# A change to a kernel

A Trainium2 kernel in Tile. Each change is traced through the code before it is run; then its result is given, and at the end why.

## The inputs

The reference program's inputs, by name, type and shape:

~~~text
L0_attn_x: float32 [1, 2048, 512]
L0_attn_ln1_g: float32 [512]
L0_attn_ln1_b: float32 [512]
L0_attn_ln2_g: float32 [512]
L0_attn_ln2_b: float32 [512]
L0_attn_tm_g: float32 [512]
L0_attn_tm_b: float32 [512]
L0_attn_time_decay: float32 [512]
L0_attn_time_first: float32 [512]
L0_attn_Wk: float32 [512, 512]
L0_attn_Wv: float32 [512, 512]
L0_attn_Wr: float32 [512, 512]
L0_attn_Wo: float32 [512, 512]
L0_attn_bo: float32 [512]
L0_attn_cm_g: float32 [512]
L0_attn_cm_b: float32 [512]
L0_attn_Wck: float32 [512, 2048]
L0_attn_Wcv: float32 [2048, 512]
L0_attn_Wcr: float32 [512, 512]
L0_ffn_gate_w: float32 [512, 32]
L0_ffn_e_bias: float32 [32]
L0_ffn_Wu: float32 [32, 512, 256]
L0_ffn_Wd: float32 [32, 256, 512]
L0_ffn_Wsu: float32 [512, 1024]
L0_ffn_Wsd: float32 [1024, 512]
~~~

## The kernel

This version passes the check below. Parts that the changes do not touch are left out, as marked.

~~~python
from contextlib import ExitStack, nullcontext
import concourse.bass as bass
import concourse.tile as tile
from concourse import mybir
from concourse._compat import with_exitstack
from concourse.masks import make_identity
F32 = mybir.dt.float32
F32R = mybir.dt.float32r
F16 = mybir.dt.float16
I32 = mybir.dt.int32
U32 = mybir.dt.uint32
AF = mybir.ActivationFunctionType
ALU = mybir.AluOpType
AX = mybir.AxisListType
PSUM = bass.MemoryType.PSUM
DRAM = bass.MemoryType.DRAM
P = 128
T = 2048
H = 512
NT = T // P
NG = T // 512
HC = H // P
NE = 32
NI = 256
TOPK = 4
NP_MAX = (T * TOPK - NE * (P + 1)) // (2 * P) + NE
NS_MAX = NE
NP_STATIC = 27
NS_STATIC = 27
NB = 2 * NP_MAX + NS_MAX
N_NEAR = 2
EXP_ZERO = -110.0
def run(gen):
    for _ in gen:
        pass
def chain(*gens):
    for gen in gens:
        yield from gen
def weave(main, n_main, side, n_side):
    done = 0
    for k, _ in enumerate(main):
        while done < (k + 1) * n_side / n_main:
            if next(side, "end") == "end":
# ... lines 44 to 49 stand in the diff
    const = ctx.enter_context(tc.tile_pool(name="const", bufs=1))
    dram = ctx.enter_context(tc.tile_pool(name="dram", bufs=1, space=DRAM))
    ps = ctx.enter_context(tc.tile_pool(name="ps", bufs=4, space=PSUM))
    apool = ctx.enter_context(tc.tile_pool(name="apool", bufs=1))
    def wk(name):
        return ps.tile([P, 512], F32, tag="wk", name=name)
    def acc(name):
        return ps.tile([P, 512], F32, tag="acc", name=name)
    def mm3(o, lhs, rhs, start, stop):
        nc.tensor.matmul(o, lhs[0], rhs[0], start=start, stop=False)
        nc.tensor.matmul(o, lhs[0], rhs[1], start=False, stop=False)
        nc.tensor.matmul(o, lhs[1], rhs[0], start=False, stop=stop)
    def lo_of(o, x, hi):
        nc.vector.tensor_tensor(o, x, hi.bitcast(F32), ALU.subtract)
    ident = const.tile([P, P], F32, name="ident")
    make_identity(nc, ident)
    ones = const.tile([P, P], F32, name="ones")
    nc.gpsimd.memset(ones, 1.0)
    mhalf = const.tile([P, 4], F32, name="mhalf")
    nc.gpsimd.memset(mhalf, -0.5)
    dist_i = const.tile([P, NT], I32, name="dist_i")
    nc.gpsimd.iota(dist_i, pattern=[[-P, NT]], base=T - 1, channel_multiplier=-1)
    dist = const.tile([P, NT], F32, name="dist")
    nc.vector.tensor_copy(dist, dist_i)
    def column(name, src):
        t = const.tile([P, HC], F32, name=name)
        with nc.allow_non_contiguous_dma(reason="a vector by partition"):
            nc.scalar.dma_start(t, src.rearrange("(c p) -> p c", p=P))
        return t
    def row(pool, name, src, n=H):
# ... lines 80 to 82 left out
    h_d = dram.tile([T, H], F32, name="h_d")
    y_d = dram.tile([NB * P, H], F32, name="y_d")
    A = [apool.tile([P, H], F32, name=f"A{i}") for i in range(NT)]
    rs0 = const.tile([P, NT], F32, name="rs0")
    nb0 = const.tile([P, NT], F32, name="nb0")
    def rstd(pool, var, eps, name):
        n = var.shape[1]
        ve = pool.tile([P, n], F32, tag="ve", name=f"ve_{name}")
        nc.vector.tensor_scalar_add(ve, var, eps)
        r = pool.tile([P, n], F32, tag="rstd", name=f"rstd_{name}")
        nc.gpsimd.tensor_tensor(r, ve, mhalf[:, :n], ALU.pow)
        return r
    def neg_mul(o, m, r):
        nc.vector.scalar_tensor_tensor(o, m, -1.0, r, ALU.mult, ALU.mult)
    def stats(pool, mv, x):
        st = pool.tile([P, 6], F32, tag="st", name="st")
        nc.vector.bn_stats(st, x)
        nc.vector.bn_aggr(mv, st)
    rt = ctx.enter_context(tc.tile_pool(name="rt", bufs=1))
    oh = [rt.tile([P, 4, TOPK, NE], F16, name=f"oh{g}") for g in range(NG)]
    wj = [rt.tile([P, 4, TOPK], F32, name=f"wj{g}") for g in range(NG)]
    mask = rt.tile([P, NT, NE], F16, name="mask")
    slot_i = rt.tile([P, NT * TOPK], I32, name="slot_i")
# ... lines 106 to 111 stand in the diff
    sm = p2ctx.enter_context(tc.tile_pool(name="sm", bufs=2))
    def load_x(i, tag="xt", bufs=5):
        xt = p2.tile([P, H], F32, tag=tag, name=f"{tag}{i}", bufs=bufs)
        nc.sync.dma_start(xt, a["attn_x"][0, i * P : (i + 1) * P, :])
# ... lines 116 to 122 stand in the diff
                yield
        mean, var = mv[:, :n, 0], mv[:, :n, 1]
        r = rstd(sm, var, 1e-5, f"a{key}")
        if save is not None:
            nc.vector.tensor_copy(rs0[:, save], r)
            neg_mul(nb0[:, save], mean, r)
        v1 = sm.tile([P, n], F32, tag="v1", name=f"v1_{key}")
        nc.vector.tensor_tensor(v1, var, r, ALU.mult)
        nc.vector.tensor_tensor(v1, v1, r, ALU.mult)
        r1 = rstd(sm, v1, 1e-12, f"b{key}")
# ... lines 133 to 139 stand in the diff
            nc.vector.scalar_tensor_tensor(x1, x1, s1[:, t : t + 1], B1, ALU.mult, ALU.add)
            stats(sm, mv2[:, t, :], x1)
            n2s.append(x1)
            yield
        r2 = rstd(sm, mv2[:, :n, 1], 1e-12, f"c{key}")
        nb2 = sm.tile([P, n], F32, tag="nb2", name=f"nb2_{key}")
        neg_mul(nb2, mv2[:, :n, 0], r2)
        for t in range(n):
            nc.scalar.activation(
# ... lines 149 to 184 stand in the diff
        EB = row(w2, "EB", a["ffn_e_bias"], NE)
        cg = column("cg", a["attn_cm_g"])
# ... lines 187 to 236 stand in the diff
        def prep_a(g, xts):
            n2s = []
            yield from ln_steps(xts, n2s, g, slice(4 * g, 4 * g + 4))
            mix = []
            for c in range(HC):
                pt = wk(f"ptm{g}_{c}")
                for t in range(4):
                    nc.tensor.transpose(
                        pt[:, t * P : (t + 1) * P], n2s[t][:, c * P : (c + 1) * P], ident)
                cs = slice(c, c + 1)
                u = p2.tile([P, 513], F32, tag="tsc", name=f"u{g}_{c}", bufs=3)
                nc.scalar.activation(u[:, 1:512], pt[:, 0:511], AF.Identity, bias=b2[:, cs], scale=k1[:, cs])
                if g == 0:
                    nc.gpsimd.tensor_copy(u[:, 0:1], k0[:, cs])
                else:
                    nc.scalar.activation(u[:, 0:1], prevn[c], AF.Identity, bias=b2[:, cs], scale=k1[:, cs])
                last = const.tile([P, 1], F32, tag=f"lastn{c}", name=f"lastn{g}_{c}", bufs=2)
                nc.scalar.copy(last, pt[:, 511:512])
                prevn[c] = last
                nc.vector.scalar_tensor_tensor(u[:, 0:512], pt, k2[:, cs], u[:, 0:512], ALU.mult, ALU.add)
                mix.append(split(u[:, 0:512], f"m{g}_{c}"))
                yield
            for t in range(4):
                s = slice(t * P, (t + 1) * P)
                pr = wk(f"pr{g}_{t}")
                for c in range(HC):
                    mm3(pr, (mix[c][0][:, s], mix[c][1][:, s]), (wr[0][:, c, :], wr[1][:, c, :]),
                        c == 0, c == HC - 1)
# ... lines 265 to 271 stand in the diff
                xt = load_x(i)
                h0 = p2.tile([P, 513], F32, tag="tsc", name=f"h0_{i}", bufs=3)[:, :H]
                nc.scalar.activation(h0, xt, AF.Identity, bias=nb0[:, i : i + 1], scale=rs0[:, i : i + 1])
                nc.vector.tensor_tensor(A[i], A[i], W2, ALU.mult)
                x2 = p2.tile([P, H], F32, tag="nat", name=f"x2_{i}", bufs=8)
                nc.vector.tensor_tensor(x2, A[i], h0, ALU.add)
                stats(sm, mv[:, t, :], x2)
                nc.gpsimd.tensor_tensor(A[i], x2, xt, ALU.add)
# ... lines 280 to 286 stand in the diff
                nc.vector.scalar_tensor_tensor(x3, x3, r3[:, t : t + 1], B3, ALU.mult, ALU.add)
                stats(sm, mv4[:, t, :], x3)
                yield
            r4 = rstd(sm, mv4[:, :, 1], 1e-12, f"e{g}")
            nb4 = sm.tile([P, 4], F32, tag="nb4", name=f"nb4_{g}")
            neg_mul(nb4, mv4[:, :, 0], r4)
            for t in range(4):
                nc.scalar.activation(x3s[t], x3s[t], AF.Identity,
                                     bias=nb4[:, t : t + 1], scale=r4[:, t : t + 1])
            yield
            xc = []
            for c in range(HC):
                pt = wk(f"ptc{g}_{c}")
# ... lines 300 to 302 left out
                x = p2.tile([P, 513], F32, tag="tsc", name=f"xcf{g}_{c}", bufs=3)
                nc.scalar.activation(
                    x[:, 1:513], pt, AF.Identity, bias=cb[:, c : c + 1], scale=cg[:, c : c + 1])
                last = const.tile([P, 1], F32, tag=f"lastc{c}", name=f"lastc{g}_{c}", bufs=2)
                nc.gpsimd.tensor_copy(last, x[:, 512:513])
                if g == 0:
                    nc.gpsimd.memset(x[:, 0:1], 0.0)
                else:
                    nc.gpsimd.tensor_copy(x[:, 0:1], prevc[c])
                prevc[c] = last
                xc.append(split(x, f"c{g}_{c}"))
# ... lines 314 to 363 stand in the diff
                    raw[:, 0, :].rearrange("p (c n) -> p c n", c=HC),
                    w_up[:, s].rearrange("(c p) n -> p c n", p=P))
            if ic >= 0:
                nc.sync.dma_start(raw[:, 1, :], w_down[ic * P : (ic + 1) * P, :])
            u = slice(0 if ic + 1 < n_ic else 1, 2 if ic >= 0 else 1)
            nc.scalar.copy(hi[:, u, :], raw[:, u, :])
            lo_of(lo[:, u, :], raw[:, u, :], hi[:, u, :])
            ws[ic] = hi, lo
        def up(ic):
            hi, lo = ws[ic - 1]
            pk = wk(f"{name}pk{ic}")
            for c in range(HC):
# ... lines 376 to 387 stand in the diff
            hi, lo = ws.pop(ic)
            kh, kl = ks.pop(ic)
            for t in range(4):
                q = slice(t * P, (t + 1) * P)
                mm3(accs[t], (kh[:, q], kl[:, q]), (hi[:, 1, :], lo[:, 1, :]), ic == 0, ic == n_ic - 1)
        load(-1)
        load(0)
        up(0)
        for ic in range(n_ic):
            if ic + 1 < n_ic:
                up(ic + 1)
# ... lines 399 to 405 stand in the diff
                            compare_op=ALU.is_gt, fill=0.0)
    iota_e = w2.tile([P, NE], F32, name="iota_e")
    ie_i = w2.tile([P, NE], I32, name="ie_i")
    nc.gpsimd.iota(ie_i, pattern=[[1, NE]], base=0, channel_multiplier=0)
    nc.vector.tensor_copy(iota_e, ie_i)
    def cmix(g):
        xc = xcs.pop(g)
        rcs = []
        for t in range(4):
            s = slice(1 + t * P, 1 + (t + 1) * P)
            pr = wk(f"prc{g}_{t}")
            for c in range(HC):
                mm3(pr, (xc[c][0][:, s], xc[c][1][:, s]), (wcr[0][:, c, :], wcr[1][:, c, :]),
                    c == 0, c == HC - 1)
            rc = p2.tile([P, H], F32, tag="rc", name=f"rc{g}_{t}", bufs=4)
            nc.scalar.activation(rc, pr, AF.Sigmoid)
            rcs.append(rc)
# ... lines 423 to 436 stand in the diff
        nb5 = sm.tile([P, 4], F32, tag="nb5", name=f"nb5_{g}")
        neg_mul(nb5, mv[:, :, 0], r5)
        yield
        hs = []
        for t in range(4):
            i = 4 * g + t
            h = p2.tile([P, H], F32, tag="nat", name=f"hn{i}", bufs=8)
# ... lines 444 to 448 left out
        for c in range(HC):
            pt = wk(f"ptg{g}_{c}")
            for t in range(4):
                nc.tensor.transpose(pt[:, t * P : (t + 1) * P], hs[t][:, c * P : (c + 1) * P], ident)
            hT = p2.tile([P, 513], F32, tag="tsc", name=f"hT{g}_{c}", bufs=3)
# ... lines 454 to 456 left out
        lg = p2.tile([P, 513], F32, tag="tsc", name=f"lg{g}", bufs=3)[:NE, :H]
# ... lines 458 to 510 left out
        pr = p2.tile([P, H], F32, tag="nat", name=f"rpr{g}", bufs=8).rearrange("p (t j e) -> p t j e", t=4, j=TOPK)
# ... lines 512 to 516 left out
        V.tensor_scalar(sw, sw, 1e-20, None, ALU.add)
        V.reciprocal(sw, sw)
        V.tensor_scalar(sw, sw, 2.5, None, ALU.mult)
        V.tensor_tensor(wj[g], wj[g], sw.unsqueeze(2).to_broadcast([P, 4, TOPK]), ALU.mult)
        with nc.allow_low_precision(reason="zeros and ones"):
            V.tensor_reduce(mask[:, 4 * g : 4 * g + 4, :], oht.rearrange("p t j e -> p t e j"), AX.X, ALU.add)
# ... lines 523 to 558 stand in the diff
    nc.gpsimd.affine_select(before, before, pattern=[[1, P]], base=0, channel_multiplier=-1,
                            compare_op=ALU.is_gt, fill=0.0)
    ones16 = rp.tile([P, P], F16, name="ones16")
    nc.gpsimd.memset(ones16, 1.0)
    tmp_i = rp.tile([P, P], I32, name="tmp_i")
    iota_q = rp.tile([P, P], F16, name="iota_q")
# ... lines 565 to 567 left out
    nc.gpsimd.iota(tok_ii, pattern=[[P, NT]], base=0, channel_multiplier=1)
    tokf = rp.tile([P, NT], F32, name="tokf")
    nc.vector.tensor_copy(tokf, tok_ii)
    k_i = rp.tile([P, NT], I32, name="k_i")
    nc.gpsimd.iota(k_i, pattern=[[P, NT]], base=0, channel_multiplier=0)
    kf = rp.tile([P, NT], F32, name="kf")
# ... lines 574 to 592 stand in the diff
        nps = rp.tile([P, 2, NE], F32, name="nps")
        V.tensor_reduce(nps[:, 1, :], ge, AX.X, ALU.add)
        V.tensor_reduce(nps[:, 0, :], ge.rearrange("p e (k o) -> p e k o", o=2)[:, :, :, 1], AX.X, ALU.add)
        V.scalar_tensor_tensor(nps[:, 1, :], nps[:, 0, :], -2.0, nps[:, 1, :], ALU.mult, ALU.add)
        V.tensor_scalar(nps[:, 1, :], nps[:, 1, :], 0.0, None, ALU.max)
# ... lines 598 to 616 left out
        lim = rp.tile([P, NE], F32, name="lim")
        V.tensor_scalar(lim, nps[:, 0, :], 2.0 * P, None, ALU.mult)
        st = rp.tile([P, 2, NE], F32, name="start")
        V.tensor_tensor(st, ends, nps, ALU.subtract)
        V.tensor_scalar(st[:, 0, :], st[:, 0, :], 2.0 * P, None, ALU.mult)
        V.tensor_scalar(st[:, 1, :], st[:, 1, :], float(P), float(2 * NP_MAX * P), ALU.mult, ALU.add)
        V.tensor_tensor(st[:, 1, :], st[:, 1, :], st[:, 0, :], ALU.subtract)
        V.tensor_tensor(st[:, 1, :], st[:, 1, :], lim, ALU.subtract)
# ... lines 625 to 679 stand in the diff
    def gather_x(pool, b):
        xg = pool.tile([P, H], F32, tag="xg", name=f"xg{b}", bufs=4)
        nc.gpsimd.indirect_dma_start(
            out=xg, out_offset=None, in_=h_d[:, :],
            in_offset=bass.IndirectOffsetOnAxis(ap=tok_i[:, b : b + 1], axis=0))
# ... lines 685 to 692 left out
    def split_w(pool, w, perm, key):
        h = pool.tile([P, 2 * H], F32R, tag="ewh", name=f"ewh{key}", bufs=4)
        l = pool.tile([P, 2 * H], F32R, tag="ewl", name=f"ewl{key}", bufs=4)
        hv, lv = perm(h), perm(l)
        nc.scalar.copy(hv, w)
        lo_of(lv, w, hv)
        return h, l
    def relu2(pool, pu, n, key):
# ... lines 701 to 709 stand in the diff
        py = wk(f"py{b}")
        for s in range(2):
            qs = slice(q[s], q[s] + P)
            ws = slice(s * H, (s + 1) * H)
            mm3(py, (k[0][:, qs], k[1][:, qs]), (wd[0][:, ws], wd[1][:, ws]), s == 0, s == 1)
# ... lines 715 to 717 left out
    def pair(pool, p):
        key = f"p{p}"
        wu, wd = expert_weights(pool, p, key)
        xv = [gather_x(pool, 2 * p + u) for u in range(2)]
# ... lines 722 to 725 left out
        xh = pool.tile([P, 2 * H], F32R, tag="exh", name=f"exh{key}")
        xl = pool.tile([P, 2 * H], F32R, tag="exl", name=f"exl{key}")
# ... lines 728 to 749 left out
    def single(pool, n):
        key = f"s{n}"
        b = 2 * NP_MAX + n
        wu, wd = expert_weights(pool, P + n, key)
        xv = gather_x(pool, b)
        yield
        wds = split_w(pool, wd.rearrange("p s n -> p (s n)"), lambda w: w, f"d{key}")
# ... lines 757 to 763 stand in the diff
        uv = wu.rearrange("p c (i s) -> p c s i", s=2)
        for s in range(2):
            for c in range(4):
                nc.tensor.matmul(pu[:, s * P : (s + 1) * P], uv[:, c, s, :], xT[:, c * P : (c + 1) * P],
                                 start=c == 0, stop=c == 3)
        k = relu2(pool, pu, 2 * P, key)
# ... lines 770 to 785 stand in the diff
            if n < NP_STATIC:
# ... lines 787 to 807 stand in the diff
                nc.vector.scalar_tensor_tensor(
                    A[i], yg, wj[g][:, t, j : j + 1], A[i], ALU.mult, ALU.add)
# ... lines 810 to 820 stand in the diff
_NAMES = [
    "attn_x", "attn_ln1_g", "attn_ln1_b", "attn_ln2_g", "attn_ln2_b", "attn_tm_g", "attn_tm_b",
    "attn_time_decay", "attn_time_first", "attn_Wv", "attn_Wr", "attn_Wo", "attn_bo", "attn_cm_g",
    "attn_cm_b", "attn_Wck", "attn_Wcv", "attn_Wcr", "ffn_gate_w", "ffn_e_bias", "ffn_Wu", "ffn_Wd",
    "ffn_Wsu", "ffn_Wsd",
# ... lines 826 to 841 left out
~~~

## The check

Each version is built for the chip and then run in the instruction-level simulator with its race detector on. The run must end, and the outputs must be finite and agree with the reference within bounds. A version can fail by a data race, a semaphore race, a deadlock, NaN or inf, wrong values, a read of memory that it has not written, or a refusal by the build. The simulator fills memory that was never written with NaN and refuses most reads of bytes that still belong to an earlier tile. Tile gives a tile its slot at its first write; tiles of one tag take their slots in the order in which the code first writes them, while other ready work may be reordered; a deadlock over slots is found when the kernel is built.

## Change 1, to the kernel above

~~~diff
--- before.py
+++ after.py
@@ -44,6 +44,13 @@
                 break
             done += 1
     run(side)
+def place(main, side, plan):
+    for n in plan:
+        for _ in range(n):
+            next(side, None)
+        next(main, None)
+    run(side)
+PLAN = (2, 0, 1, 5, 0, 3, 4, 4, 1, 1, 1)
 @with_exitstack
 def fused_kernel(ctx, tc, a, out):
     nc = tc.nc
@@ -106,6 +113,7 @@
     tok_i = rt.tile([P, NB], I32, name="tok_i")
     eb_i = rt.tile([1, 2 * P], I32, name="eb_i")
     over_i = rt.tile([1, 1], I32, name="over_i")
+    ff = ctx.enter_context(tc.tile_pool(name="ff", bufs=2))
     p2ctx = ctx.enter_context(ExitStack())
     w2 = p2ctx.enter_context(tc.tile_pool(name="w2", bufs=1))
     p2 = p2ctx.enter_context(tc.tile_pool(name="p2", bufs=2))
@@ -116,7 +124,7 @@
         return xt
     def ln_steps(xts, n2s, key, save=None):
         n = len(xts)
-        mv = sm.tile([P, 4, 2], F32, tag="mv", name=f"mv0_{key}")
+        mv = sm.tile([P, 4, 2], F32, tag="mv", name=f"mv0_{key}", bufs=4)
         for t in range(n):
             stats(sm, mv[:, t, :], xts[t])
             if t % 2:
@@ -133,7 +141,7 @@
         s1 = sm.tile([P, n], F32, tag="s1", name=f"s1_{key}")
         nc.vector.tensor_tensor(s1, r, r1, ALU.mult)
         yield
-        mv2 = sm.tile([P, 4, 2], F32, tag="mv", name=f"mv1_{key}")
+        mv2 = sm.tile([P, 4, 2], F32, tag="mv", name=f"mv1_{key}", bufs=4)
         for t in range(n):
             x1 = p2.tile([P, H], F32, tag="nat", name=f"x1_{key}_{t}", bufs=8)
             nc.vector.scalar_tensor_tensor(x1, xts[t], mv[:, t, 0:1], G1, ALU.subtract, ALU.mult)
@@ -149,36 +157,101 @@
                 n2s[t], n2s[t], AF.Identity, bias=nb2[:, t : t + 1], scale=r2[:, t : t + 1])
         yield
     def split(src, key):
-        h = p2.tile([P, 513], F32R, tag="xh", name=f"xh{key}", bufs=8)
-        nc.scalar.copy(h[:, : src.shape[1]], src)
-        l = p2.tile([P, 513], F32R, tag="xl", name=f"xl{key}", bufs=8)
-        lo_of(l[:, : src.shape[1]], src, h[:, : src.shape[1]])
+        n = src.shape[1]
+        h = ff.tile([P, 513], F32R, tag="xh", name=f"xh{key}", bufs=8)
+        nc.scalar.copy(h[:, :n], src)
+        l = ff.tile([P, 513], F32R, tag="xl", name=f"xl{key}", bufs=8)
+        lo_of(l[:, :n], src, h[:, :n])
         return h, l
     with ExitStack() as w1ctx:
         w1 = w1ctx.enter_context(tc.tile_pool(name="w1", bufs=1))
         td1 = w1.tile([1, H], F32, name="td1")
         nc.sync.dma_start(td1, a["attn_time_decay"].rearrange("(o h) -> o h", o=1))
-        xnear = []
-        for i in range(NT - N_NEAR, NT):
-            xnear.append(w1.tile([P, H], F32, name=f"xnear{i}"))
-            nc.sync.dma_start(xnear[-1], a["attn_x"][0, i * P : (i + 1) * P, :])
-        x0s = [load_x(i) for i in range(4)]
+        xnear = [load_x(i) for i in range(NT - 2, NT)]
         G1 = row(w2, "G1", a["attn_ln1_g"])
         B1 = row(w2, "B1", a["attn_ln1_b"])
+        wv_raw = []
+        for u in range(2):
+            wv_raw.append(ff.tile([P, 2, H], F32, tag="fraw", name=f"wv_raw{u}"))
+            nc.sync.dma_start(
+                wv_raw[u], a["attn_Wv"][2 * u * P : 2 * (u + 1) * P, :].rearrange("(c p) n -> p c n", p=P))
         TD = row(w1, "TD", a["attn_time_decay"])
         g2 = column("g2", a["attn_tm_g"])
         b2 = column("b2", a["attn_tm_b"])
         tf = column("tf", a["attn_time_first"])
-        wg = w1.tile([P, HC, H], F32, name="wg")
-        nc.sync.dma_start(wg, a["attn_Wv"].rearrange("(c p) n -> p c n", p=P))
+        x0s = [load_x(i) for i in range(3)]
         def split_w(name, src):
             hi, lo = [w2.tile([P, HC, H], F32R, name=f"{name}_{x}") for x in ("hi", "lo")]
             for c in range(HC):
                 raw = p2.tile([P, H], F32, tag="nat", name=f"{name}raw{c}", bufs=8)
                 nc.sync.dma_start(raw, src[c * P : (c + 1) * P, :])
                 nc.scalar.copy(hi[:, c, :], raw)
-                lo_of(lo[:, c, :], raw, hi[:, c, :])
+                nc.gpsimd.tensor_tensor(lo[:, c, :], raw, hi[:, c, :].bitcast(F32), ALU.subtract)
             return hi, lo
+        k0 = const.tile([P, HC], F32, name="k0")
+        k1 = const.tile([P, HC], F32, name="k1")
+        k2 = const.tile([P, HC], F32, name="k2")
+        nc.vector.tensor_tensor(k0, tf, b2, ALU.mult)
+        nc.vector.tensor_scalar(k1, tf, -1.0, 1.0, ALU.mult, ALU.add)
+        nc.vector.tensor_tensor(k1, k1, g2, ALU.mult)
+        nc.vector.tensor_tensor(k2, tf, g2, ALU.mult)
+        tdmax = w1.tile([1, 1], F32, name="tdmax")
+        nc.vector.reduce_max(tdmax, td1, axis=AX.X)
+        far = w1.tile([1, 1], I32, name="far")
+        nc.vector.tensor_scalar(far, tdmax, EXP_ZERO / (N_NEAR * P), None, ALU.is_ge)
+        vm = const.tile([P, HC], F32, name="vm")
+        nc.gpsimd.memset(vm, 0.0)
+        wv = []
+        for u in range(2):
+            hi = ff.tile([P, 2, H], F32R, tag="fhi", name=f"wv_hi{u}")
+            nc.scalar.copy(hi, wv_raw[u])
+            lo = ff.tile([P, 2, H], F32R, tag="flo", name=f"wv_lo{u}")
+            for c in range(2):
+                nc.gpsimd.tensor_tensor(lo[:, c, :], wv_raw[u][:, c, :], hi[:, c, :].bitcast(F32), ALU.subtract)
+            wv.append((hi, lo))
+        def decayed(n2s, i0):
+            decs = []
+            for u in range(2):
+                d = p2.tile([P, H], F32, tag="nat", name=f"dec{i0 + u}", bufs=8)
+                nc.scalar.activation(d, TD, AF.Exp, scale=dist[:, i0 + u : i0 + u + 1])
+                decs.append(d)
+            xs = []
+            for b in range(2):
+                pt = wk(f"ptv{i0}_{b}")
+                x = p2.tile([P, 513], F32, tag="tsc", name=f"xv{i0}_{b}", bufs=3)
+                for c in range(2):
+                    for u in range(2):
+                        o = c * 2 * P + u * P
+                        nc.tensor.transpose(pt[:, o : o + P], n2s[u][:, (2 * b + c) * P : (2 * b + c + 1) * P], ident)
+                    k = 2 * b + c
+                    o = slice(c * 2 * P, (c + 1) * 2 * P)
+                    nc.scalar.activation(x[:, o], pt[:, o], AF.Identity, bias=b2[:, k : k + 1], scale=g2[:, k : k + 1])
+                xs.append(split(x[:, 0:512], f"v{i0}_{b}"))
+            for u in range(2):
+                pv = acc(f"v{i0 + u}")
+                for c in range(HC):
+                    o = slice(c % 2 * 2 * P + u * P, c % 2 * 2 * P + (u + 1) * P)
+                    mm3(pv, [x[:, o] for x in xs[c // 2]], [w[:, c % 2, :] for w in wv[c // 2]], c == 0, c == HC - 1)
+                nc.vector.tensor_tensor(decs[u], pv, decs[u], ALU.mult)
+            ps_ = wk(f"vsum{i0}")
+            for hc in range(HC):
+                for u in range(2):
+                    nc.tensor.matmul(ps_[:, hc : hc + 1], decs[u][:, hc * P : (hc + 1) * P], ones[:, 0:1],
+                                     start=u == 0, stop=u == 1)
+            nc.vector.tensor_tensor(vm, vm, ps_[:, :HC], ALU.add)
+        n2s = []
+        near_ln = ln_steps(xnear, n2s, "near")
+        next(near_ln)
+        far_v = nc.values_load(far, min_val=0, max_val=1)
+        with tc.If(far_v > 0):
+            for i in range(0, NT - N_NEAR, 2):
+                n2f = []
+                run(ln_steps([load_x(i + u, "rc", 4) for u in range(2)], n2f, f"f{i}"))
+                decayed(n2f, i)
+        run(near_ln)
+        wr = split_w("wr", a["attn_Wr"])
+        x0s.append(load_x(3))
+        decayed(n2s, NT - N_NEAR)
         BO = row(w1, "BO", a["attn_bo"])
         G3 = row(w2, "G3", a["attn_ln2_g"])
         B3 = row(w2, "B3", a["attn_ln2_b"])
@@ -187,50 +260,6 @@
         cb = column("cb", a["attn_cm_b"])
         gw = w2.tile([P, HC, NE], F32, name="gw")
         nc.scalar.dma_start(gw, a["ffn_gate_w"].rearrange("(c p) e -> p c e", p=P))
-        Dacc = w1.tile([P, H], F32, name="Dacc")
-        nc.gpsimd.memset(Dacc, 0.0)
-        Ms = w1.tile([P, HC, H], F32, name="Ms")
-        nc.gpsimd.memset(Ms, 0.0)
-        k0 = const.tile([P, HC], F32, name="k0")
-        k1 = const.tile([P, HC], F32, name="k1")
-        k2 = const.tile([P, HC], F32, name="k2")
-        nc.vector.tensor_tensor(k0, tf, b2, ALU.mult)
-        nc.vector.tensor_scalar(k1, tf, -1.0, 1.0, ALU.mult, ALU.add)
-        nc.vector.tensor_tensor(k1, k1, g2, ALU.mult)
-        nc.vector.tensor_tensor(k2, tf, g2, ALU.mult)
-        def decayed(M, n2, i, start, stop):
-            d = p2.tile([P, H], F32, tag="nat", name=f"dec{i}", bufs=8)
-            nc.scalar.activation(d, TD, AF.Exp, scale=dist[:, i : i + 1])
-            nc.vector.tensor_tensor(Dacc, Dacc, d, ALU.add)
-            dh, dl = split(d, f"d{i}")
-            nh, nl = split(n2, f"n{i}")
-            for c in range(HC):
-                s = slice(c * P, (c + 1) * P)
-                mm3(M[c], (nh[:, s], nl[:, s]), (dh[:, :H], dl[:, :H]), start, stop)
-        tdmax = w1.tile([1, 1], F32, name="tdmax")
-        nc.vector.reduce_max(tdmax, td1, axis=AX.X)
-        far = w1.tile([1, 1], I32, name="far")
-        nc.vector.tensor_scalar(far, tdmax, EXP_ZERO / (N_NEAR * P), None, ALU.is_ge)
-        far_v = nc.values_load(far, min_val=0, max_val=1)
-        with tc.If(far_v > 0):
-            M2 = [acc(f"M2_{c}") for c in range(HC)]
-            n_far = NT - N_NEAR
-            for i in range(0, n_far, 2):
-                xf = []
-                for k in (i, i + 1):
-                    xf.append(load_x(k, "nat", 8))
-                n2s = []
-                run(ln_steps(xf, n2s, f"f{i}"))
-                for k in (0, 1):
-                    decayed(M2, n2s[k], i + k, i + k == 0, i + k == n_far - 1)
-            for c in range(HC):
-                nc.vector.tensor_tensor(Ms[:, c, :], Ms[:, c, :], M2[c], ALU.add)
-        n2s = []
-        run(ln_steps(xnear, n2s, "near"))
-        M = [acc(f"M{c}") for c in range(HC)]
-        for k in range(N_NEAR):
-            decayed(M, n2s[k], NT - N_NEAR + k, k == 0, k == N_NEAR - 1)
-        wr = split_w("wr", a["attn_Wr"])
         prevn = [None] * HC
         prevc = [None] * HC
         xcs = {}
@@ -265,7 +294,7 @@
                 nc.scalar.activation(A[4 * g + t], pr, AF.Sigmoid)
                 yield
         def prep_b(g):
-            mv = sm.tile([P, 4, 2], F32, tag="mv", name=f"mv3_{g}")
+            mv = sm.tile([P, 4, 2], F32, tag="mv", name=f"mv3_{g}", bufs=4)
             x3s = []
             for t in range(4):
                 i = 4 * g + t
@@ -280,7 +309,7 @@
                 x3s.append(x2)
                 yield
             r3 = rstd(sm, mv[:, :, 1], 1e-12, f"d{g}")
-            mv4 = sm.tile([P, 4, 2], F32, tag="mv", name=f"mv4_{g}")
+            mv4 = sm.tile([P, 4, 2], F32, tag="mv", name=f"mv4_{g}", bufs=4)
             for t in range(4):
                 x3 = x3s[t]
                 nc.vector.scalar_tensor_tensor(x3, x3, mv[:, t, 0:1], G3, ALU.subtract, ALU.mult)
@@ -314,50 +343,23 @@
                 yield
             xcs[g] = xc
         run(prep_a(0, x0s))
-        for c in range(HC):
-            nc.vector.tensor_tensor(Ms[:, c, :], Ms[:, c, :], M[c], ALU.add)
-        bwp = wk("bwp")
-        for hc in range(HC):
-            for c in range(HC):
-                nc.tensor.matmul(
-                    bwp[:, hc : hc + 1], wg[:, c, hc * P : (hc + 1) * P], b2[:, c : c + 1],
-                    start=c == 0, stop=c == HC - 1,
-                )
-        bw = const.tile([P, HC], F32, name="bw")
-        nc.vector.tensor_copy(bw, bwp[:, :HC])
-        pd = wk("pd")
-        for hc in range(HC):
-            nc.tensor.matmul(pd[:, hc : hc + 1], Dacc[:, hc * P : (hc + 1) * P], ones[:, 0:1],
-                             start=True, stop=True)
-        for c in range(HC):
-            nc.vector.scalar_tensor_tensor(
-                Ms[:, c, :], Ms[:, c, :], g2[:, c : c + 1], wg[:, c, :], ALU.mult, ALU.mult)
-        pv = wk("pv")
-        for hc in range(HC):
-            for c in range(HC):
-                nc.tensor.matmul(
-                    pv[:, hc : hc + 1], Ms[:, c, hc * P : (hc + 1) * P], ones[:, 0:1],
-                    start=c == 0, stop=c == HC - 1)
-        vm = w1.tile([P, HC], F32, name="vm")
-        nc.vector.tensor_tensor(vm, bw, pd[:, :HC], ALU.mult)
-        nc.vector.tensor_tensor(vm, vm, pv[:, :HC], ALU.add)
         pw = wk("pw")
         for c in range(HC):
             wo = p2.tile([P, H], F32, tag="nat", name=f"wo{c}", bufs=8)
             nc.sync.dma_start(wo, a["attn_Wo"][c * P : (c + 1) * P, :])
             vb = w1.tile([P, P], F32, tag="vb", name=f"vb{c}", bufs=2)
-            nc.vector.tensor_scalar(vb, ones, vm[:, c : c + 1], None, ALU.mult)
+            nc.scalar.mul(vb, ones, vm[:, c : c + 1])
             nc.tensor.matmul(pw, vb, wo, start=c == 0, stop=c == HC - 1)
         W2 = const.tile([P, H], F32, name="W2")
         nc.vector.tensor_tensor(W2, pw, BO, ALU.add)
         wcr = split_w("wcr", a["attn_Wcr"])
         run(prep_b(0))
-    def ffn(pool, name, n_ic, w_up, w_down, rhs, accs):
+    def ffn(name, n_ic, w_up, w_down, rhs, accs):
         ws, ks = {}, {}
         def load(ic):
-            raw = pool.tile([P, 2, H], F32, tag="fraw", name=f"{name}raw{ic}")
-            hi = pool.tile([P, 2, H], F32R, tag="fhi", name=f"{name}hi{ic}")
-            lo = pool.tile([P, 2, H], F32R, tag="flo", name=f"{name}lo{ic}")
+            raw = ff.tile([P, 2, H], F32, tag="fraw", name=f"{name}raw{ic}")
+            hi = ff.tile([P, 2, H], F32R, tag="fhi", name=f"{name}hi{ic}")
+            lo = ff.tile([P, 2, H], F32R, tag="flo", name=f"{name}lo{ic}")
             if ic + 1 < n_ic:
                 s = slice((ic + 1) * P, (ic + 2) * P)
                 nc.sync.dma_start(
@@ -376,12 +378,12 @@
                 q = slice(c * P, (c + 1) * P)
                 mm3(pk, (hi[:, 0, q], lo[:, 0, q]), (rhs[c][0][:, 0:512], rhs[c][1][:, 0:512]),
                     c == 0, c == HC - 1)
-            r = pool.tile([P, H], F32, tag="fr", name=f"{name}r{ic}")
+            r = ff.tile([P, H], F32, tag="fr", name=f"{name}r{ic}")
             nc.scalar.activation(r, pk, AF.Relu)
             nc.scalar.activation(r, r, AF.Square)
-            kh = pool.tile([P, H], F32R, tag="fkh", name=f"{name}kh{ic}")
+            kh = ff.tile([P, H], F32R, tag="fkh", name=f"{name}kh{ic}")
             nc.vector.tensor_copy(kh, r)
-            kl = pool.tile([P, H], F32R, tag="fkl", name=f"{name}kl{ic}")
+            kl = ff.tile([P, H], F32R, tag="fkl", name=f"{name}kl{ic}")
             lo_of(kl, r, kh)
             ks[ic] = kh, kl
         def down(ic):
@@ -399,7 +401,6 @@
                 load(ic + 1)
             down(ic)
             yield
-    p3 = p2ctx.enter_context(tc.tile_pool(name="p3", bufs=2))
     lt = w2.tile([P, 4, 4], F32, name="lt")
     nc.gpsimd.memset(lt, 1.0)
     nc.gpsimd.affine_select(lt, lt, pattern=[[1, 4], [-1, 4]], base=0, channel_multiplier=0,
@@ -423,14 +424,14 @@
             if t % 2:
                 yield
         vc = [acc(f"vc{g}_{t}") for t in range(4)]
-        yield from ffn(p3, f"c{g}_", 16, a["attn_Wck"], a["attn_Wcv"], xc, vc)
+        yield from ffn(f"c{g}_", 16, a["attn_Wck"], a["attn_Wcv"], xc, vc)
         for t in range(4):
             i = 4 * g + t
             nc.vector.tensor_tensor(rcs[t], rcs[t], vc[t], ALU.mult)
             nc.vector.tensor_tensor(A[i], A[i], rcs[t], ALU.add)
     def route(g):
         V = nc.vector
-        mv = sm.tile([P, 4, 2], F32, tag="mv", name=f"mv5_{g}")
+        mv = sm.tile([P, 4, 2], F32, tag="mv", name=f"mv5_{g}", bufs=4)
         for t in range(4):
             stats(sm, mv[:, t, :], A[4 * g + t])
         r5 = rstd(sm, mv[:, :, 1], 1e-5, f"f{g}")
@@ -523,36 +524,7 @@
         for i in range(4 * g, 4 * g + 4):
             V.tensor_tensor(cum[:, i + 1, :], cum[:, i, :], mask[:, i, :], ALU.add)
         yield
-    def load_h(pool, g, out_):
-        hs = []
-        for t in range(4):
-            i = 4 * g + t
-            h = pool.tile([P, H], F32, tag="nat", name=f"hl{i}", bufs=8 if pool is p2 else 4)
-            nc.sync.dma_start(h, h_d[i * P : (i + 1) * P, :])
-            hs.append(h)
-        for c in range(HC):
-            pt = wk(f"pth{g}_{c}")
-            for t in range(4):
-                nc.tensor.transpose(pt[:, t * P : (t + 1) * P], hs[t][:, c * P : (c + 1) * P], ident)
-            h = pool.tile([P, 513], F32R, tag="xh", name=f"hh{g}_{c}", bufs=8 if pool is p2 else 6)
-            nc.scalar.copy(h[:, 0:512], pt)
-            l = pool.tile([P, 513], F32R, tag="xl", name=f"hlo{g}_{c}", bufs=8 if pool is p2 else 6)
-            lo_of(l[:, 0:512], pt, h[:, 0:512])
-            out_.append((h, l))
-            yield
-    def shared(pool, g, hT):
-        ac = [acc(f"so{g}_{t}") for t in range(4)]
-        yield from ffn(pool, f"s{g}_", 8, a["ffn_Wsu"], a["ffn_Wsd"], hT, ac)
-        for t in range(4):
-            i = 4 * g + t
-            nc.vector.tensor_tensor(A[i], A[i], ac[t], ALU.add)
-    def fill_y():
-        zero = p2.tile([P, H], F32, tag="nat", name="zero", bufs=8)
-        nc.gpsimd.memset(zero, 0.0)
-        for b in list(range(2 * NP_STATIC, 2 * NP_MAX)) + list(range(2 * NP_MAX + NS_STATIC, NB)):
-            nc.scalar.dma_start(y_d[b * P : (b + 1) * P, :], zero)
-            if b % 4 == 3:
-                yield
+        yield from rank_group(g)
     rp = p2ctx.enter_context(tc.tile_pool(name="rp", bufs=1))
     before = rp.tile([P, P], F16, name="before")
     nc.gpsimd.memset(before, 1.0)
@@ -574,19 +546,74 @@
     nc.vector.tensor_copy(kf, k_i)
     cum = rp.tile([P, NT + 1, NE], F16, name="cum")
     nc.gpsimd.memset(cum[:, 0, :], 0.0)
+    rank = rp.tile([P, NT, NE], F32, name="rank")
+    qs = [rp.tile([P, 4 * TOPK], F32, name=f"qs{g}") for g in range(NG)]
+    def rank_group(g):
+        V = nc.vector
+        ts = slice(4 * g, 4 * g + 4)
+        pk = wk(f"prank{g}")
+        nc.tensor.matmul(pk[:, : 4 * NE], before, mask[:, ts, :].rearrange("p t e -> p (t e)"), start=True, stop=False)
+        nc.tensor.matmul(pk[:, : 4 * NE], ones16, cum[:, ts, :].rearrange("p t e -> p (t e)"), start=False, stop=True)
+        nc.scalar.copy(rank[:, ts, :].rearrange("p t e -> p (t e)"), pk[:, : 4 * NE])
+        yield
+        rj = pick(rank, g, f"rank{g}")
+        q_i = rp.tile([P, 4 * TOPK], I32, tag="q_i", name=f"q_i{g}")
+        V.tensor_copy(q_i, rj)
+        V.tensor_scalar(q_i, q_i, P - 1, None, ALU.bitwise_and)
+        V.tensor_copy(qs[g], q_i)
+        yield
+    def pick(x, g, key):
+        pr = p2.tile([P, H], F32, tag="nat", name=f"pick{key}", bufs=8)
+        pr = pr.rearrange("p (t j e) -> p t j e", t=4, j=TOPK)
+        nc.vector.tensor_tensor(
+            pr, oh[g], x[:, 4 * g : 4 * g + 4, :].unsqueeze(2).to_broadcast([P, 4, TOPK, NE]), ALU.mult)
+        r = rp.tile([P, 4 * TOPK], F32, tag="picked", name=f"picked{key}", bufs=4)
+        nc.vector.tensor_reduce(r.rearrange("p (t j) -> p t j", t=4), pr, AX.X, ALU.add)
+        return r
+    qh_space = [w.rearrange("p c n -> p (c n)").bitcast(F16) for w in wr]
+    def qh_of(k):
+        return qh_space[k // 32][:, k % 32 * P : (k % 32 + 1) * P]
+    def spread_q(g):
+        for k in range(4 * TOPK * g, 4 * TOPK * (g + 1)):
+            c = k % (4 * TOPK)
+            nc.vector.tensor_scalar(qh_of(k), iota_q, qs[g][:, c : c + 1], tokf[:, k // TOPK : k // TOPK + 1],
+                                    ALU.is_equal, ALU.mult)
+            if k % 4 == 3:
+                yield
+    def load_h(pool, tag, bufs, g, out_):
+        hs = []
+        for t in range(4):
+            i = 4 * g + t
+            h = pool.tile([P, H], F32, tag=tag, name=f"hl{i}", bufs=bufs)
+            nc.sync.dma_start(h, h_d[i * P : (i + 1) * P, :])
+            hs.append(h)
+        for c in range(HC):
+            pt = wk(f"pth{g}_{c}")
+            for t in range(4):
+                nc.tensor.transpose(pt[:, t * P : (t + 1) * P], hs[t][:, c * P : (c + 1) * P], ident)
+            out_.append(split(pt, f"h{g}_{c}"))
+            yield
+    def shared(g, hT):
+        ac = [acc(f"so{g}_{t}") for t in range(4)]
+        yield from ffn(f"s{g}_", 8, a["ffn_Wsu"], a["ffn_Wsd"], hT, ac)
+        for t in range(4):
+            i = 4 * g + t
+            nc.vector.tensor_tensor(A[i], A[i], ac[t], ALU.add)
+    def fill_y():
+        zero = p2.tile([P, H], F32, tag="nat", name="zero", bufs=8)
+        nc.gpsimd.memset(zero, 0.0)
+        for b in list(range(2 * NP_STATIC, 2 * NP_MAX)) + list(range(2 * NP_MAX + NS_STATIC, NB)):
+            nc.scalar.dma_start(y_d[b * P : (b + 1) * P, :], zero)
+            if b % 4 == 3:
+                yield
     def slots():
         V = nc.vector
         def wide(name):
             return p2.tile([P, H], F32, tag="nat", name=name, bufs=8)
-        pk = wk("prank")
-        nc.tensor.matmul(pk, before, mask.rearrange("p t e -> p (t e)"), start=True, stop=False)
-        nc.tensor.matmul(pk, ones16, cum[:, :NT, :].rearrange("p t e -> p (t e)"), start=False, stop=True)
         pc = wk("pcnt")
         nc.tensor.matmul(pc[:, :NE], ones16, cum[:, NT, :], start=True, stop=True)
         cnt = rp.tile([P, NE], F32, name="cnt")
         V.tensor_copy(cnt, pc[:, :NE])
-        rank = wide("rank")
-        nc.scalar.copy(rank, pk)
         ge = wide("ge").rearrange("p (e k) -> p e k", e=NE)
         V.tensor_tensor(ge, cnt.unsqueeze(2).to_broadcast([P, NE, NT]),
                         kf.unsqueeze(1).to_broadcast([P, NE, NT]), ALU.is_gt)
@@ -625,55 +652,49 @@
         def by_e(x):
             return x.unsqueeze(1).to_broadcast([P, NT, NE])
         slot = wide("slot").rearrange("p (t e) -> p t e", e=NE)
-        rv = rank.rearrange("p (t e) -> p t e", e=NE)
-        V.tensor_tensor(slot, rv, by_e(lim), ALU.is_ge)
+        V.tensor_tensor(slot, rank, by_e(lim), ALU.is_ge)
         V.tensor_tensor(slot, slot, by_e(st[:, 1, :]), ALU.mult)
-        V.tensor_tensor(rv, rv, by_e(st[:, 0, :]), ALU.add)
-        V.tensor_tensor(slot, slot, rv, ALU.add)
-        yield
-        sj = rp.tile([P, NT, TOPK], F32, name="sj")
+        V.tensor_tensor(rank, rank, by_e(st[:, 0, :]), ALU.add)
+        V.tensor_tensor(slot, slot, rank, ALU.add)
+        yield
+        n = NT * TOPK
+        sj = rp.tile([P, n], F32, name="sj")
         for g in range(NG):
-            pr = wide(f"spr{g}").rearrange("p (t j e) -> p t j e", t=4, j=TOPK)
-            for t in range(4):
-                V.tensor_tensor(pr[:, t], oh[g][:, t],
-                                slot[:, 4 * g + t].unsqueeze(1).to_broadcast([P, TOPK, NE]), ALU.mult)
-            V.tensor_reduce(sj[:, 4 * g : 4 * g + 4, :], pr, AX.X, ALU.add)
-            yield
-        n = NT * TOPK
-        sjf = sj.rearrange("p t j -> p (t j)")
-        V.tensor_copy(slot_i, sjf)
+            gs = slice(4 * TOPK * g, 4 * TOPK * (g + 1))
+            V.tensor_copy(sj[:, gs], pick(slot, g, f"slot{g}"))
+        V.tensor_copy(slot_i, sj)
         b_i = rp.tile([P, n], I32, name="b_i")
         V.tensor_scalar(b_i, slot_i, 7, None, ALU.logical_shift_right)
         bf = rp.tile([P, n], F32, name="bf")
         V.tensor_copy(bf, b_i)
-        qf = rp.tile([P, n], F32, name="qf")
-        V.scalar_tensor_tensor(qf, bf, -float(P), sjf, ALU.mult, ALU.add)
-        yield
+        yield
+        yield from spread_q(3)
         ptok = wk("ptok")
         for k in range(n):
-            i = k // TOPK
-            qh = rp.tile([P, P], F16, tag="qh", name=f"qh{k}", bufs=4)
-            V.tensor_scalar(qh, iota_q, qf[:, k : k + 1], None, ALU.is_equal)
             bh = rp.tile([P, NB], F16, tag="bh", name=f"bh{k}", bufs=4)
-            V.tensor_scalar(bh, iota_q[:, :NB], bf[:, k : k + 1], tokf[:, i : i + 1],
-                            ALU.is_equal, ALU.mult)
-            nc.tensor.matmul(ptok[:, :NB], qh, bh, start=k == 0, stop=k == n - 1)
-            if k % 4 == 3:
+            V.tensor_scalar(bh, iota_q[:, :NB], bf[:, k : k + 1], None, ALU.is_equal)
+            nc.tensor.matmul(ptok[:, :NB], qh_of(k), bh, start=k == 0, stop=k == n - 1)
+            if k % 16 == 15:
                 yield
         V.tensor_copy(tok_i, ptok[:, :NB])
         yield
     def prep(g):
         yield from prep_a(g, [load_x(4 * g + t) for t in range(4)])
         yield from prep_b(g)
-    N_PREP, N_ROUTE, N_CMIX, N_SLOTS = 31, 8, 18, 25
-    hT0 = []
+    N_PREP, N_ROUTE, N_CMIX = 29, 11, 18
+    hT = [[] for _ in range(NG)]
     weave(cmix(0), N_CMIX, prep(1), N_PREP)
     weave(cmix(1), N_CMIX, chain(prep(2), route(0)), N_PREP + N_ROUTE)
     weave(cmix(2), N_CMIX, chain(prep(3), route(1)), N_PREP + N_ROUTE)
-    weave(cmix(3), N_CMIX, chain(route(2), load_h(p2, 0, hT0), fill_y()), N_ROUTE + 4 + 12)
-    weave(shared(p3, 0, hT0), 8, chain(route(3), slots()), N_ROUTE + N_SLOTS)
+    weave(cmix(3), N_CMIX,
+          chain(route(2), spread_q(0), spread_q(1), spread_q(2), load_h(p2, "nat", 8, 0, hT[0]), fill_y()),
+          N_ROUTE + 3 * 4 + 4 + 6)
+    s1 = shared(1, hT[1])
+    place(chain(shared(0, hT[0]), s1), chain(route(3), load_h(p2, "nat", 8, 1, hT[1]), slots()), PLAN)
+    run(load_h(p2, "nat", 8, 2, hT[2]))
     p2ctx.close()
     wloads = []
+    KB = 2
     def expert_of(col):
         with tc.issue_after(wloads[-2].ins) if len(wloads) > 1 else nullcontext():
             return nc.sync.value_load(eb_i[0:1, col : col + 1], min_val=0, max_val=NE - 1)
@@ -701,9 +722,9 @@
         r = pool.tile([P, H], F32, tag="er", name=f"er{key}")
         nc.scalar.activation(r[:, :n], pu[:, :n], AF.Relu)
         nc.scalar.activation(r[:, :n], r[:, :n], AF.Square)
-        kh = pool.tile([P, H], F32R, tag="ekh", name=f"ekh{key}")
+        kh = pool.tile([P, H], F32R, tag="ekh", name=f"ekh{key}", bufs=KB)
         nc.vector.tensor_copy(kh[:, :n], r[:, :n])
-        kl = pool.tile([P, H], F32R, tag="ekl", name=f"ekl{key}")
+        kl = pool.tile([P, H], F32R, tag="ekl", name=f"ekl{key}", bufs=KB)
         lo_of(kl[:, :n], r[:, :n], kh[:, :n])
         return kh, kl
     def down_y(pool, k, q, wd, b):
@@ -757,7 +778,7 @@
         px = wk(f"px{key}")
         for c in range(4):
             nc.tensor.transpose(px[:, c * P : (c + 1) * P], xv[:, c, :], ident)
-        xT = pool.tile([P, 2 * H], F32, tag="exT", name=f"exT{key}")[:, :H]
+        xT = pool.tile([P, H], F32, tag="exT", name=f"exT{key}")
         nc.scalar.copy(xT, px)
         yield
         pu = wk(f"pu{key}")
@@ -770,16 +791,15 @@
         yield
         down_y(pool, k, (0, P), wds, b)
         yield
+    DEEP = (0, 1, 2, 3)
+    ORDER = (1, 2, 3, 0)
     def pipelined(blocks):
-        live, depth = [], 4
-        blocks = list(blocks)
-        for k in range(len(blocks) + depth - 1):
-            for d in reversed(range(depth)):
-                if 0 <= k - d < len(blocks):
-                    next(blocks[k - d])
+        for k in range(len(blocks) + DEEP[3]):
+            for d in ORDER:
+                if 0 <= k - DEEP[d] < len(blocks):
+                    next(blocks[k - DEEP[d]])
             yield
     with ExitStack() as p4ctx:
-        pf = p4ctx.enter_context(tc.tile_pool(name="pf", bufs=2))
         pe = p4ctx.enter_context(tc.tile_pool(name="pe", bufs=2))
         blocks = []
         for n in range(max(NP_STATIC, NS_STATIC)):
@@ -787,21 +807,19 @@
                 blocks.append(pair(pe, n))
             if n < NS_STATIC:
                 blocks.append(single(pe, n))
-        hT1 = []
-        weave(pipelined(blocks), len(blocks) + 3, chain(load_h(pf, 1, hT1), shared(pf, 1, hT1)), 13)
+        weave(pipelined(blocks), len(blocks) + DEEP[3], s1, 6)
         over_v = nc.values_load(over_i, min_val=0, max_val=1)
         wloads.clear()
         with tc.If(over_v > 0):
             run(pipelined([pair(pe, n) for n in range(NP_STATIC, NP_MAX)]
                           + [single(pe, n) for n in range(NS_STATIC, NS_MAX)]))
     with ExitStack() as p5ctx:
-        pf = p5ctx.enter_context(tc.tile_pool(name="pf2", bufs=2))
         pc = p5ctx.enter_context(tc.tile_pool(name="pc", bufs=2))
         def combine(i, store):
             g, t = i // 4, i % 4
             for j in range(TOPK):
                 k = i * TOPK + j
-                yg = pc.tile([P, H], F32, tag="yg", name=f"yg{k}", bufs=12)
+                yg = pc.tile([P, H], F32, tag="yg", name=f"yg{k}", bufs=16)
                 nc.gpsimd.indirect_dma_start(
                     out=yg, out_offset=None, in_=y_d[:, :],
                     in_offset=bass.IndirectOffsetOnAxis(ap=slot_i[:, k : k + 1], axis=0))
@@ -810,11 +828,9 @@
             if store:
                 nc.scalar.dma_start(out[0, i * P : (i + 1) * P, :], A[i])
             yield
-        hT2, hT3 = [], []
-        run(load_h(pf, 2, hT2))
-        weave(shared(pf, 2, hT2), 8, chain(*[combine(i, True) for i in range(8)]), 8)
-        run(load_h(pf, 3, hT3))
-        weave(shared(pf, 3, hT3), 8,
+        weave(shared(2, hT[2]), 8,
+              chain(load_h(pc, "hn", 4, 3, hT[3]), *[combine(i, True) for i in range(8)]), 12)
+        weave(shared(3, hT[3]), 8,
               chain(*[combine(i, True) for i in range(8, 12)], *[combine(i, False) for i in range(12, NT)]), 8)
         for i in range(12, NT):
             nc.scalar.dma_start(out[0, i * P : (i + 1) * P, :], A[i])
~~~

### Trace

1. The diff in order.
 - New `place` and `PLAN`, which change trace order only.
 - Pool `ff` (bufs=2) opens before `p2ctx`. It takes the `xh`/`xl` tags (8 each) and the `fraw`, `fhi`, `flo`, `fr`, `fkh`, `fkl` tags. `p3`, `pf` and `pf2` go.
 - Tag `mv` gets bufs=4. `xnear` moves to tag `xt` (5 slots).
 - `wv_raw`, `wv` and a new `decayed` replace `Ms`, `Dacc`, `wg` and `bw`. `vm` moves to `const`.
 - `near_ln` is started before the `tc.If` and finished after it. The far loads use tag `rc`.
 - `split_w` computes its low part on GpSimd. `vb` moves to ScalarE.
 - `rank_group`, `pick`, `qs`, `spread_q` and `qh_of` are new. The last writes F16 into the bytes of `wr`.
 - `load_h`, `shared`, `slots` and the weave calls change. `s1 = shared(1, hT[1])` is split between `place` and the expert `weave`.
 - `KB`, `exT`, `DEEP`/`ORDER`, `yg` with 16 slots, and tag `hn` in `pc`.

2. Slots at the start. `xt` holds 2 `xnear` and 3 `x0s` tiles, which is 5 of 5. `load_x(3)` comes after `run(near_ln)`, whose x1 step is the last reader of `xnear`, so two slots free up. Does the near `mv`, alive across the `If`, block the far loop? It holds one of 4 slots, and each far pass needs two (`mv0_f`, `mv1_f`), which are free again after their readers. Three slots serve them. In `nat`, near x1 (2), `wr` raws (4) and `decs` (2) make 8 of 8, and the raws need nothing later to be released. Closed.

3. The new `decayed`. The value wanted is the sum over tokens of decay · ((g2·n2+b2)·Wv). `x` at b=1 holds chunks 2 and 3 at columns 0..255 and 256..511, and the offset inside is `c*2*P + u*P`. The reader at c=3, u=1 takes `c % 2 * 2 * P + u * P` = 384..511 of `xs[1]` with `wv[1][:, 1, :]`. These match. `pt` is 512 fp32, one bank. In `vsum`, each column's two matmuls (`start=u == 0`, `stop=u == 1`) finish before the next column's start. The Trainium skill's PSUM page says a first matmul clears the bank's bits but not its data, so finished columns keep their sums. `vm` is zeroed by the memset before either caller. The old form g2·Ms·Wv + bw·Dacc is the same algebra. Closed.

4. GpSimd operands: `raw`, `hi` and `lo` are all SBUF, as are `wv_raw` and its parts. No PSUM operand reaches GpSimd. In `load_h`, `split(pt, ...)` reads PSUM on ScalarE, then on VectorE with one PSUM input and one SBUF input. That stays within the one PSUM tensor input allowed to VectorE.

5. Ranks. `rank_group(g)` reads `cum[:, 4g..4g+3]`. Group g=3 writes `cum[:, 13..16]` first, and `cum[:, 12]` came from g=2. `q = rank & 127` replaces slot − 128·b. The starts are multiples of 256 or 128, and `lim` is a multiple of 256, so slot mod 128 equals rank mod 128 in both branches. `pick` uses a pattern with t, j, e as three free dims, which fits the three-dimensional tensor_tensor layout. Closed.

6. `qh_of`: `wr` is [P,4,512] of 4 bytes, which is 4096 F16 per half. k=31 ends at 4096, k=32 starts the second tile, and k=63 ends at 4096. The last matmul reader of `wr` is `prep_a(3)`, traced in the `cmix(2)` weave, while `spread_q(0)` is traced in the `cmix(3)` weave, so tracked WAR edges order them. `spread_q(3)` runs in `slots` after `route(3)` wrote `qs[3]`. Token·[q] times [b] gives the old product, and 2047 is exact in F16. Closed.

7. `xh` slots. While `shared(0)` runs, `hT[0]` takes 4 and `hT[1]` takes 4. `load_h(..., 2, ...)` needs 4 more, and `hT[0]` has no reader after `shared(0)`. In phase 5, `hT[2]` and `hT[3]` take 8. PSUM: `s1` holds the four `acc` banks and experts use `wk`. No cycle appears.

8. Is `hT[1]` filled before `s1` starts? `place` gives the side 2+0+1+5+0+3+4+4+1 = 20 steps before the ninth `next(main)`. `route(3)` takes about 10 or 11 (the old count of 8 plus two in `rank_group`; the new constant says 11) and `load_h` 4, so 15 at most. Filled.

9. Correction to the interest of step 8: what state is `s1` in when `place` returns? `PLAN` has 11 entries, so `main` is advanced 11 times. `ffn` for `shared` has `n_ic` = 8 and one `yield` per trip, so calls 1..8 are `shared(0)`. Call 9 ends it and enters `s1`, which stops after `down(0)`. Call 10 ends after `down(1)` and call 11 after `down(2)`. The outer object is then suspended at `yield from gen` inside `chain`, with `gen` being `s1`.

10. Who keeps that outer generator alive? It is the temporary `chain(shared(0, hT[0]), s1)`, named only as `main` inside `place`. After `run(side)` the function returns, the last reference goes, and Python closes the suspended generator. Closing a generator suspended in `yield from` also closes the inner one. The separate name `s1` keeps the object but does not keep it open. So `s1` is closed after trip 2.

11. Consequence in `weave(pipelined(blocks), len(blocks) + DEEP[3], s1, 6)`: the first `next(side, "end")` gives `"end"`, the loop breaks, and the final `run(side)` finds nothing. No Python error is raised. Trips ic=3..7 of `s1_` are never traced, nor are the lines after `yield from ffn(...)` in `shared`: `nc.vector.tensor_tensor(A[i], A[i], ac[t], ALU.add)` for i = 4..7. Nothing else adds the shared expert for group 1: `combine(i, True)` adds only routed rows and stores `A[i]`. Rows 512..1023 of `out` therefore lack the whole shared-expert term.

12. Does the cut stream stop something earlier? The four `so1` accumulators have writers and no reader. Their last accessors are ordinary matmuls, so the slots are released. `hT[1]` and the loaded weight tiles likewise end at their last accessors. No wait depends on an untraced instruction, and the `A` tiles hold finite, written values.

13. Remaining places. `ORDER` (1, 2, 3, 0) calls a block's steps on separate trips, in order d=0..3 as k grows, and `len(blocks) + DEEP[3]` trips drain all of them. `load_h(pc, "hn", 4, 3, ...)` has four slots for four tiles. `ff` in the expert phase about replaces `pf`: two more `xh` and `xl` each against four fewer `nat`, near equal bytes. Some pool lines are left out, so no full total is formed.

14. Weighing. Slot and rank questions close. The closed `s1` is certain on every schedule, because it is settled while the code is traced. It leaves out a term for 512 tokens. The forecast is wrong values, with a small reserve for a build refusal over space or an operand in lines left out.

Verdict before the run: it gives wrong values (chance of passing: 5 in 100).

### Result

The version deadlocked.

~~~text
DeadlockException: Deadlock detected!
Tile xt3_1032 (needed by I-1033, InstDMACopy from kernel.py::123) is waiting for a slot of tag 'xt' of pool 'p2' (bufs=5); all of that tag's slots are held by xt0_152, xt14_132, xt15_134, xt1_154, xt2_156.
Tile mv0_f0_207 (needed by I-202, BassTileConditionalBlock from kernel.py::246) is waiting for a slot of tag 'mv' of pool 'sm' (bufs=4); only 1 of that tag's slots is held (by mv0_near_181), but this control-flow block can't start until as many are free as its body uses.
Tile c0_raw1_1665 (needed by I-1668, InstDMACopy from kernel.py::365) is waiting for a slot of tag 'fraw' of pool 'ff' (bufs=2); all of that tag's slots are held by c0_raw-1_1612, c0_raw0_1618.
Tile c0_hi-1_1613 (needed by I-1616, InstTensorCopy from kernel.py::371) is waiting for a slot of tag 'fhi' of pool 'ff' (bufs=2); all of that tag's slots are held by wv_hi0_171, wv_hi1_176.
If the tiles on a line above must be live at the same time, raise bufs= for their tag or give some of them another tag.
  line 854, in kernel: with tile.TileContext(nc) as tc:
~~~

## Trying a fix

The `mv` line names the root. `next(near_ln)` writes `mv0_near_181` before the `tc.If` and stops; its readers come in `run(near_ln)` after the block. The body asks for two `mv` tiles in each of seven far passes, so it needs all 4 slots free at its start, while one is held until after it. The `xt`, `fraw` and `fhi` lines follow: `xt14_132`, `xt15_134` and `wv_hi0_171`, `wv_hi1_176` have readers behind the block. Step 2 counted three slots as enough, which misses the block rule. Raising bufs would leave a body of 14 tiles asking for more, so the near tile needs its own tag. Steps 9 to 11 found a second fault that the deadlock hides: the temporary `chain` closes `s1` when `place` returns. One named chain must serve both calls.

~~~diff
--- before.py
+++ after.py
@@ -125,5 +125,6 @@
     def ln_steps(xts, n2s, key, save=None):
         n = len(xts)
-        mv = sm.tile([P, 4, 2], F32, tag="mv", name=f"mv0_{key}", bufs=4)
+        near = key == "near"
+        mv = sm.tile([P, 4, 2], F32, tag="mvn" if near else "mv", name=f"mv0_{key}", bufs=1 if near else 4)
         for t in range(n):
             stats(sm, mv[:, t, :], xts[t])
@@ -690,6 +691,6 @@
           chain(route(2), spread_q(0), spread_q(1), spread_q(2), load_h(p2, "nat", 8, 0, hT[0]), fill_y()),
           N_ROUTE + 3 * 4 + 4 + 6)
-    s1 = shared(1, hT[1])
-    place(chain(shared(0, hT[0]), s1), chain(route(3), load_h(p2, "nat", 8, 1, hT[1]), slots()), PLAN)
+    s01 = chain(shared(0, hT[0]), shared(1, hT[1]))
+    place(s01, chain(route(3), load_h(p2, "nat", 8, 1, hT[1]), slots()), PLAN)
     run(load_h(p2, "nat", 8, 2, hT[2]))
     p2ctx.close()
@@ -808,5 +809,5 @@
             if n < NS_STATIC:
                 blocks.append(single(pe, n))
-        weave(pipelined(blocks), len(blocks) + DEEP[3], s1, 6)
+        weave(pipelined(blocks), len(blocks) + DEEP[3], s01, 6)
         over_v = nc.values_load(over_i, min_val=0, max_val=1)
         wloads.clear()
~~~

With tag `mvn`, no slot of a tag from which the printed `If` body takes new tiles is held across the block: `near_ln` has by then made only its `mv0` tile and finished `st` tiles. The near steps then run and free `xt` and `fhi`. The named chain keeps the five remaining trips and the final adds of group 1. The new tile costs 32 bytes per partition. What remains is the SBUF total with `ff` beside `p2`, which looks tight and rests partly on left-out lines, and faults the early stop hid. Chance of passing: 70 in 100.

The patched version was refused by the build.

~~~text
DOES NOT COMPILE: [INTERNAL_ERROR] [NCC_INLA001] Unhandled exception with message: === BIR verification failed ===
Reason: Instruction output is consumed by FP32r matmult I-1238 but is not rounded to FP32r
Instruction: I-5292
Opcode: TensorScalarPtr
Instruction Source: (TensorScalarPtr: I-5292)Source Kernel "kernel:"File "kernel.py",line 580
Output index: 0
Argument AP:
Access Pattern: [[4096,128],[1,128]]
Offset: 0
Memory Location: {wr_hi_1014}@SB<0,134880>(128x8192)#Internal DebugInfo: <wr_hi_1014||[128, 4, 512]>
[cut]
~~~

### A second try, on top of the first

The deadlock is gone, so the first cause held; a build refusal that it hid now shows. The named chain is not yet tested. The message, cut at its end, says that I-5292, a TensorScalarPtr, writes `wr_hi_1014`, a location that FP32r matmul I-1238 consumes, without rounding to FP32r. `qh_space` makes an F16 view of the F32R tiles of `wr`, and `spread_q` writes through `qh_of` with `tensor_scalar`. The verifier judges the location, although the `mm3` readers in `prep_a` come earlier. A repair can use F16 tiles of their own in the same bytes: 32 blocks of 128 halves are 8192 bytes per partition, exactly one `wr` half. Sharing its tag does that without the 16 KiB that separate tiles would add. The view covers both halves, so both are replaced.

~~~diff
--- before.py
+++ after.py
@@ -183,5 +183,5 @@
         x0s = [load_x(i) for i in range(3)]
         def split_w(name, src):
-            hi, lo = [w2.tile([P, HC, H], F32R, name=f"{name}_{x}") for x in ("hi", "lo")]
+            hi, lo = [w2.tile([P, HC, H], F32R, tag=f"{name}_{x}", name=f"{name}_{x}") for x in ("hi", "lo")]
             for c in range(HC):
                 raw = p2.tile([P, H], F32, tag="nat", name=f"{name}raw{c}", bufs=8)
@@ -572,5 +572,5 @@
         nc.vector.tensor_reduce(r.rearrange("p (t j) -> p t j", t=4), pr, AX.X, ALU.add)
         return r
-    qh_space = [w.rearrange("p c n -> p (c n)").bitcast(F16) for w in wr]
+    qh_space = [w2.tile([P, 32 * P], F16, tag=f"wr_{x}", name=f"qh_{x}") for x in ("hi", "lo")]
     def qh_of(k):
         return qh_space[k // 32][:, k % 32 * P : (k % 32 + 1) * P]
~~~

Each F16 tile is its own location with no FP32r reader, and takes the slot of `wr_hi` or `wr_lo` at its first write, in `spread_q(0)` or `spread_q(2)`. The last `wr` readers, in `prep_a(3)`, are traced before that and do not depend on it, so the wait ends. The byte total stays the same. Remaining risks are another refusal behind this one, and numbers not yet seen, such as the rank path or the restored group 1 term. Chance of passing: 80 in 100.

The patched version passed the check.

The run confirms that the three mends together satisfy the check (the patched version was not run on a chip); no run tested the named chain alone. The patch cures the faults and keeps the early near statistics, the shared `wr` bytes and the split of the shared experts. The F16 tiles take the same writes into the slots that `wr` held, again after its last readers, so that mend meets a rule of the build and repairs no value. "Raising bufs would leave a body of 14 tiles asking for more" goes too far: fifteen slots would hold its fourteen tiles and the near one.

## Why change 1 failed

Tile schedules an `If` as one unit, and by the message its body's slots must be free before it starts. The near readers follow the block. The first of them writes a `ve` tile in `rstd`, a tag that the body also uses, and tiles of one tag are first written in code order; of the later readers, one uses its result and the others write `x1` tiles of tag `nat`, which the body also uses. The message does not print that half. Before the change, `run(ln_steps(xnear, n2s, "near"))` stood wholly after the block.

The refusal adds a second rule: a writer such as this `tensor_scalar` into a location that an FP32r matmul consumes must round to FP32r, even where no such matmul reads that write. Before the change, `qh` had F16 tiles of its own in `rp`.

On a chip. The build stops while the instructions are being ordered, so no program exists and nothing reaches a chip.

The trace in hindsight. Step 2 asked the right question and closed it wrongly. "Three slots serve them" assumed that the block takes slots pass by pass, as straight code would. The printed `next(near_ln)` before the `If` and `run(near_ln)` after it showed the tile held across. Step 7's "No cycle appears" looked only at later phases.

Step 6 closed `qh_of` on capacity and order, which hold. It did not ask which dtype the build expects of writers into an F32R tile.

Steps 9 to 11 stand on recount: eleven calls of `main` leave `s1` after trip 2, and `yield from gen` closes it when the temporary `chain` is dropped. That would leave out group 1's shared-expert term, but no run showed it, since change 1, the only version with that fault, stopped in the build. The patched version holds the outer chain in `s01` and hands the same object to `place` and `weave`. Step 14 ranked that fault first, though a build deadlock precedes any output.

To carry over. When a generator is started before a `tc.If` and finished after it, list every tile alive across the block and every tag it shares with the body. Require the body's whole slot need to be free beside the held tiles, without waiting for readers that are ordered after the block. When the dead bytes of a tile that an FP32r matmul reads are reused by writers that do not round to FP32r, give them a new tile on the same tag, not a view of the old one.
